# A change to a kernel

A Trainium2 kernel in raw Bass. Each change is traced through the code before it is run; then its result is given, and at the end why.

## The inputs

From the reference program:

~~~python
kernel_name = 'mk_decoder_preln_d2_seqx_r4_871ee4'
~~~

The reference program's inputs, by name, type and shape:

~~~text
x: float32 [8, 100, 256]
ctx_1024: float32 [8, 361, 256]
mask_BxS2_ik1: int32 [8, 361]
mask_BxS2_bk0: bool [8, 361]
L0_attn_Wq: float32 [256, 256]
L0_attn_bq: float32 [256]
L0_attn_Wk: float32 [256, 256]
L0_attn_bk: float32 [256]
L0_attn_Wv: float32 [256, 256]
L0_attn_bv: float32 [256]
L0_attn_Wo: float32 [256, 256]
L0_attn_bo: float32 [256]
L0_attn_pos_emb: float32 [1, 16, 250]
L0_xattn_Wq: float32 [256, 256]
L0_xattn_bq: float32 [256]
L0_xattn_Wk: float32 [256, 256]
L0_xattn_bk: float32 [256]
L0_xattn_Wv: float32 [256, 256]
L0_xattn_bv: float32 [256]
L0_ffn_Wr: float32 [256, 8]
L0_ffn_br: float32 [8]
L0_ffn_W1: float32 [8, 256, 256]
L0_ffn_b1: float32 [8, 256]
L0_ffn_W2: float32 [8, 256, 256]
L0_ffn_b2: float32 [8, 256]
L1_attn_W_aiv: float32 [256, 3072]
L1_attn_decay_bias: float32 [1024]
L1_attn_W_mix: float32 [1024, 256]
L1_attn_b_mix: float32 [256]
L1_xattn_Wq: float32 [256, 256]
L1_xattn_bq: float32 [256]
L1_xattn_Wk: float32 [256, 256]
L1_xattn_bk: float32 [256]
L1_xattn_Wv: float32 [256, 256]
L1_xattn_bv: float32 [256]
L1_xattn_Wo: float32 [256, 256]
L1_xattn_bo: float32 [256]
L1_ffn_weight: float32 [256, 256]
~~~

## The kernel

This version passes the check below. Parts that the changes do not touch are left out, as marked.

~~~python
from contextlib import ExitStack
import numpy as np
import concourse.bass as bass
from concourse import mybir
F32 = mybir.dt.float32
BF16 = mybir.dt.bfloat16
I32 = mybir.dt.int32
U32 = mybir.dt.uint32
U8 = mybir.dt.uint8
ALU = mybir.AluOpType
ACT = mybir.ActivationFunctionType
AX = mybir.AxisListType
B, T, D = 8, 100, 256
S = 361
H, DK = 16, 16
E = 8
N = B * T
CAP = N // E
P = 128
KT = D // P
HH = P // DK
G = 2
GB = B // G
GC = GB * T
EPS = 1e-5
MASKED = -1e30
REC = 1024
RT = REC // P
CHUNK = 64
TP = T + 1
FLOOR = 1e-10
NPOS = B + 1
SJ = [(0, 121), (121, 121), (242, 119)]
NJ = len(SJ)
PARTS = [(0, 0), (0, 1), (0, 2), (1, 0), (1, 1), (2, 0)]
ROW_MASK = len(PARTS) * DK
ROW_MAX = ROW_MASK + 1
KROWS = ROW_MAX + 3
HG = 4
VW = DK + 1
KSLOTS = 4
PSLOTS = 4
C_BQ0, C_BK0, C_BV0, C_BQX, C_BK1, C_BQ1, C_BV1, C_DEC, C_B1 = 0, 2, 4, 6, 8, 10, 12, 14, 22
NCB = C_B1 + 2 * E
R_BO0, R_BVX, R_BMIX, R_BO1 = range(4)
ROWBIAS = {0: R_BO0, 1: R_BVX, 3: R_BMIX, 4: R_BO1}
NBLOCKS = 6
def build(nc, a, out):
    ctx = ExitStack()
    with ctx:
        def sb(name, shape, dt=F32):
            return ctx.enter_context(nc.sbuf_tensor(name, shape, dt))
        def sem(name):
            return ctx.enter_context(nc.semaphore(name))
        def dram(name, shape, dt=F32):
            return nc.dram_tensor(name, shape, dt, kind="Internal").ap()
        PS = [ctx.enter_context(nc.psum_tensor(f"bank{i}", [P, 512], F32)) for i in range(8)]
        X = sb("X", [T, B, D])
        XN = sb("XN", [T, B, D])
        XT = sb("XT", [P, KT, N])
        identf = sb("identf", [P, P])
        identb = sb("identb", [P, P], BF16)
        onesf = sb("onesf", [P, P])
        onesb = sb("onesb", [P, P], BF16)
        tri = sb("tri", [T, T], BF16)
        selb = sb("selb", [B, B, T], BF16)
        negn = sb("negn", [P, B])
        ev8 = sb("ev8", [T, B, E])
        mhalf = sb("mhalf", [T, GB])
        zrow = sb("zrow", [T, D])
        CB = sb("CB", [P, NCB])
        RB = sb("RB", [T, 4, D])
        BR = sb("BR", [T, E])
# ... lines 74 to 76 left out
        DD = sb("DD", [P, B])
        CF = sb("CF", [P, NPOS])
        MW = 24 + HH + 24
        M = sb("M", [P, MW])
        PEM = sb("PEM", [P, NPOS, MW])
        SELT = sb("SELT", [P, B * KT, P])
        W0 = sb("W0", [P, 4, KT, D])
        WMIX = W0[:].rearrange("p a k d -> p (a k) d")
        WX = sb("WX", [P, 3, KT, D])
        WQK = sb("WQK", [P, KT, D])
        W4 = sb("W4", [P, 4, KT, D])
        WR = sb("WR", [P, KT, E])
        WF = sb("WF", [P, KT, D])
        WN = sb("WN", [P, KT, D])
        fs = sb("fs", [P, 4])
        st6 = sb("st6", [T, B, 6])
        mv = sb("mv", [T, B, 2])
        ve = sb("ve", [T, B])
        rstd = sb("rstd", [T, B])
        mki = sb("mki", [B, S], I32)
        mkx = sb("mkx", [B, S], BF16)
        mk8 = sb("mk8", [B, S], U8)
        mk4 = sb("mk4", [B, S], BF16)
        CT = sb("CT", [P, KT, B * S])
        small = sb("small", [T, 14 * B * E])
        RA = sb("RA", [P, 8200])
        RBG = sb("RBG", [P, 2 * 3 * REC])
        RC = sb("RC", [P, 6500])
        RV = sb("RV", [P, B * NJ * H * VW])
        def part(region, at, *dims, dt=F32):
            n = int(np.prod(dims))
            words = n if dt != BF16 else (n + 1) // 2
            v = region[:, at:at + words]
            if dt != F32:
                v = v.bitcast(dt)
            names = "abcd"[:len(dims)]
            if len(dims) > 1:
                v = v.rearrange("p (" + " ".join(names) + ") -> p " + " ".join(names),
                                **dict(zip(names, dims)))
            return v
# ... lines 117 to 119 left out
        KP = [part(RA, 5124 + 1083 * i, 3, KT, S, dt=BF16) for i in range(2)]
        PB = [part(RC, 800 * i, B, T) for i in range(5)]
        GA = part(RC, 4000, B, T)
        AC = part(RC, 4800, B, T)
        AL = part(RC, 5600, B, T)
        MX = part(RC, 6400, T)
        RS = part(RA, 7290, T)
        QKV = [part(RV, 1600 * i, KT, N) for i in range(3)]
        CN = part(RBG, 0, NJ, B, D)
        QK = part(RC, 0, KT, N)
        PX = [part(RC, 1600 + 364 * i, S) for i in range(2)]
        PT1 = [part(RC, 2400 + 300 * i, NJ, T) for i in range(2)]
        PC = part(RC, 3000, KT, N)
        W1 = part(RA, 0, E, KT, D)
        W2 = part(RA, 4096, E, KT, D)
        HT = [part(RC, 200 * i, KT, CAP) for i in range(2)]
        EO = part(RC, 400, E, D)
        B2 = part(RC, 2448, E, D)
        WA = part(RBG, 0, KT, 3 * REC)
        DEC = part(RA, 0, RT, B, TP)
        UU = part(RC, 0, RT, B, TP)
        CTF = CT[:].rearrange("p k s -> p (k s)")
        SQ = [part(CTF, 808 * i, B, TP) for i in range(4)]
        CD = part(CTF, 808 * 4, B, TP)
        BT = [part(CTF, 808 * (5 + i), B, TP) for i in range(2)]
        V4 = part(RV, 0, B * NJ, H, VW)
        KS = [part(r, H * S // 2 * i, H, S, dt=BF16) for r in (RA, RBG) for i in range(2)]
        QS = part(RC, 0, H, N, dt=BF16)
        P4 = [part(CTF, 1600 * i, H * T) for i in range(3)] + [
            part(SELT[:].rearrange("p a b -> p (a b)"), 0, H * T)]
        QW = part(CTF, 4800, KT, GC)
        QP = part(WX[:].rearrange("p a k d -> p (a k d)"), 0, 3, KT, GC, dt=BF16)
        NM = sb("NM", [T, 2, H])
        NP = sb("NP", [T, 2, 3, H], BF16)
        NT = [sb(f"NT{i}", [3 * H, T], BF16) for i in range(2)]
        OS = part(WQK[:].rearrange("p k d -> p (k d)"), 0, HG * T)
        RC4 = sb("RC4", [T, H])
        ON = zrow[:].rearrange("p (h d) -> p h d", h=H)
        OT = [part(PEM[:].rearrange("p n x -> p (n x)"), KT * T * i, KT, T) for i in range(2)]
        def tiny(i, n=B * E):
            return small[:, i * B * E:i * B * E + n]
        def tbe(i):
            return tiny(i).rearrange("p (b e) -> p b e", b=B)
        def tb(i):
            return tiny(i, B)
# ... lines 165 to 170 left out
        ld_x = [sem(f"ld_x{g}") for g in range(G)]
# ... lines 172 to 187 left out
        consts = sem("consts")
        dve_link = sem("dve_link")
        act_link = sem("act_link")
        pool_link = sem("pool_link")
        var_ready = sem("var_ready")
        rstd_ready = sem("rstd_ready")
        xn_ready = sem("xn_ready")
        xn_tr = sem("xn_tr")
# ... lines 196 to 198 left out
        x_new = sem("x_new")
# ... lines 200 to 258 left out
        mx_mm = sem("mx_mm")
        mx_out = sem("mx_out")
        np_ready = sem("np_ready")
        np_tr = sem("np_tr")
        np_out = sem("np_out")
        st_mm = sem("st_mm")
        st_exp = sem("st_exp")
        pv_mm = sem("pv_mm")
        pv_zero = sem("pv_zero")
        os_out = sem("os_out")
        os_tr = sem("os_tr")
        on_ready = sem("on_ready")
        on_tr = sem("on_tr")
        ot_out = sem("ot_out")
        class Link:
            def __init__(self, eng, semaphore):
                self.eng, self.sem, self.n = eng, semaphore, 0
            def __call__(self, ins):
                self.n += 1
                ins.then_inc(self.sem, 1)
                self.eng.wait_ge(self.sem, self.n)
        SIDE = ([("qk", 0)] + [("k", b) for b in range(5)] + [("f", 0), ("v", 0)]
                + [x for i in range(3) for x in (("k", 5 + i), ("v", 1 + i))]
                + [("v", b) for b in range(4, B)])
        SIDE_AT = {"qkv": 1, "prod4": 2, "prod8": 3, "prod12": 4, "prod16": 5, "ln1": 8,
                   "b1_1": 9, "b1_2": 10, "b1_3": 11, "b1_4": 12, "b1_6": 13, "b1_7": 14,
                   "ln2": 15, "route": 18}
        def side_items(point, done):
            n = SIDE_AT.get(point, 0)
            items = list(range(done[0], n))
            done[0] = max(done[0], n)
            return items
        UNITS = [(s, k) for odd in range(2) for k in range(KT) for s in range(odd, B, 2)]
        POOL_UNITS = [u for u in range(len(UNITS)) if u % 4 == 3]
        DVE_UNITS = [u for u in range(len(UNITS)) if u % 4 != 3]
        PSLOT = {u: i % 3 for i, u in enumerate(DVE_UNITS)} | {u: 3 + i % 2 for i, u in enumerate(POOL_UNITS)}
        SUM_POOL = [u for u in range(2 * B) if u % 3 == 1]
        SUM_DVE = [u for u in range(2 * B) if u % 3 != 1]
        SSLOT = {u: i % 3 for i, u in enumerate(SUM_DVE)} | {u: 3 + i % 2 for i, u in enumerate(SUM_POOL)}
        def run_block4(maxima=None, parts_tr=None, scores=None, weighted=None, sums_tr=None, out_tr=None,
                       out_mm=None, exps=None, parts_out=None, ot_evac=None, row_max=None, os_evac=None,
                       normalise=None, add=None):
            def call(f, *args):
                if f is not None:
                    f(*args)
            units = HG * NJ
            for i in range(B + 4):
                for h in range(H):
                    if i < B:
                        call(maxima, i, h)
                        call(row_max, i, h)
                    b = i - 3
                    if 0 <= b < B:
                        if h == 1:
                            call(weighted, b, NJ - 1)
                            call(os_evac, b)
                        if h == 3:
                            call(sums_tr, b)
                            call(normalise, b)
                        if h == 7:
                            call(out_tr, b)
                            call(ot_evac, b)
                        if h == 9:
                            call(out_mm, b)
                            call(add, b)
                    if h == 5 and 0 <= i - 1 < B:
                        call(parts_tr, i - 1)
                        call(parts_out, i - 1)
                    b = i - 2
                    if 0 <= b < B:
                        for u in range(h * units // H, (h + 1) * units // H):
                            call(scores, b, u)
                            call(exps, b, u)
                            if u == 6:
                                call(weighted, b, 0)
                            if u == 10:
                                call(weighted, b, 1)
        def y_before(L):
            return B * (L - (1 if L > 2 else 0))
        def sum_keys(dve, v, u, used, done_sem):
            dve.wait_ge(used, u + 1)
            v.tensor_reduce(O0[:, u % KT, (u // KT) * T:(u // KT) * T + T],
                            PB[SSLOT[u]].rearrange("p s t -> p t s"), AX.X, ALU.add).then_inc(done_sem, 1)
        block = ctx.enter_context(nc.Block())
        @block.sync
        def _(sp):
            xd = a["x"].rearrange("b t d -> t b d")
            for g in range(G):
                sp.dma_start(X[:, GB * g:GB * g + GB, :], xd[:, GB * g:GB * g + GB, :]).then_inc(ld_x[g], 16)
            sp.dma_start(CB[:], a["colbias"]).then_inc(ld["cb"], 16)
            def weights(dst, names, s):
                for i, n in enumerate(names):
                    sp.dma_start(dst[:, i], a[n].rearrange("(k p) n -> p k n", p=P)).then_inc(s, 16)
# ... lines 352 to 395 left out
            def load_keys(b):
                s = b % KSLOTS
                for r, (kp, _) in enumerate(PARTS):
                    sp.dma_start(KS[s][DK * r:DK * r + DK], k_parts[kp, :, b, :].rearrange(heads, d=DK)
                                 ).then_inc(ks_ld[s], 16)
                sp.dma_start(KS[s][ROW_MASK:ROW_MASK + 1],
                             mask_d[b:b + 1].unsqueeze(1).broadcast_to([1, H, S])).then_inc(ks_ld[s], 16)
                ones = ones_d.rearrange("a b -> (a b)")[0:S].unsqueeze(0).unsqueeze(0)
                sp.dma_start(KS[s][ROW_MAX:KROWS], ones.broadcast_to([3, H, S])).then_inc(ks_ld[s], 16)
# ... lines 405 to 425 left out
            for b in range(B):
                sp.wait_ge(np_out, b + 1)
                for i in range(3):
                    sp.dma_start(QS[ROW_MAX + i:ROW_MAX + i + 1, :, b * T:b * T + T],
                                 NT[b % 2][H * i:H * i + H]).then_inc(nm_ld[b % 2], 16)
                if b >= 1 and b - 1 + KSLOTS < B:
                    sp.wait_ge(st_mm, HG * NJ * b)
                    load_keys(b - 1 + KSLOTS)
            for b in range(B):
                sp.wait_ge(x_new, B * (NBLOCKS - 1) + b + 1)
                sp.dma_start(out[b], X[:, b, :]).then_inc(out_st, 16)
            sp.wait_ge(out_st, 16 * B)
            sp.wait_ge(zero_st, 16)
        @block.gpsimd
        def _(pool):
            gp = nc.gpsimd
            link = Link(pool, pool_link)
            NQ = ALU.not_equal
            gp.memset(onesb[:], 1.0)
            gp.memset(mhalf[:], -0.5)
            link(gp.memset(identf[:], 0.0))
            link(gp.affine_select(out=identf[:], in_=identf[:], compare_op=NQ, fill=1.0, base=0,
                                  pattern=[[-1, P]], channel_multiplier=1))
            link(gp.memset(zrow[:], 0.0))
            gp.memset(onesf[:], 1.0).then_inc(consts, 1)
            link(gp.memset(M[:], 1.0))
            link(gp.affine_select(out=M[:], in_=M[:], compare_op=ALU.is_ge, fill=0.0, base=DK * 24,
# ... lines 453 to 455 left out
            gp.iota(negn[:], pattern=[[-1, B]], base=0, channel_multiplier=0,
                    allow_small_or_imprecise_dtypes=True).then_inc(consts, 1)
            pool.wait_ge(ld["pe"], 16)
            link(gp.tensor_tensor(DD[:], PE9[:, 1:NPOS], PE9[:, 0:B], ALU.subtract))
            gp.tensor_copy(CF[:, 0:1], PE9[:, 0:1])
            gp.tensor_copy(CF[:, 1:2], DD[:, 0:1])
            link(gp.tensor_tensor(CF[:, 2:NPOS], DD[:, 1:B], DD[:, 0:B - 1], ALU.subtract))
            gp.tensor_tensor(PEM[:], M[:].unsqueeze(1).broadcast_to([P, NPOS, MW]),
                             CF[:].unsqueeze(2).broadcast_to([P, NPOS, MW]), ALU.mult
                             ).then_inc(consts, 1)
            link(gp.memset(SELT[:], 0.0))
            sv = SELT[:].rearrange("p u (h d) -> p u h d", h=HH)
# ... lines 468 to 470 left out
            def bias(L):
                if L in ROWBIAS:
                    pool.wait_ge(xn_ready, B * L + B)
                    pool.wait_ge(ld["rows"], 32)
                    gp.tensor_tensor(X[:], X[:], RB[:, ROWBIAS[L]].unsqueeze(1).broadcast_to([T, B, D]),
                                     ALU.add).then_inc(bias_added, 1)
            def rsqrt(L):
                for g in range(G):
                    pool.wait_ge(var_ready, G * L + g + 1)
                    gp.tensor_tensor(rstd[:, GB * g:GB * g + GB], ve[:, GB * g:GB * g + GB], mhalf[:],
                                     ALU.pow).then_inc(rstd_ready, 1)
            def split_key(b):
                if b >= 2:
                    pool.wait_ge(k_st[b % 2], 16 * 3 * (b // 2))
                pool.wait_ge(side_out, SIDE.index(("k", b)) + 1)
                link(gp.tensor_tensor(K32, K32, KP[b % 2][:, 0], ALU.subtract))
                link(gp.tensor_copy(KP[b % 2][:, 1], K32))
                gp.tensor_tensor(KP[b % 2][:, 2], K32, KP[b % 2][:, 1], ALU.subtract).then_inc(k_split, 1)
            rsqrt(0)
            pool.wait_ge(qkv_out, 8)
            q0, k0 = QKV[1], QKV[0]
            for i, u in enumerate(POOL_UNITS):
                s, k = UNITS[u]
                if i >= 2:
                    pool.wait_ge(prod_used, POOL_UNITS[i - 2] + 1)
                gp.tensor_tensor(PB[PSLOT[u]], k0[:, k].rearrange("p (s t) -> p s t", s=B),
                                 q0[:, k, s * T:s * T + T].unsqueeze(1).broadcast_to([P, B, T]),
# ... lines 498 to 505 left out
            gp.tensor_copy(identb[:], identf[:])
            gp.iota(ev8[:], pattern=[[0, B], [-1, E]], base=E, channel_multiplier=0,
                    allow_small_or_imprecise_dtypes=True).then_inc(consts, 1)
            pool.wait_ge(ld["masks"], 32)
            gp.tensor_scalar(mkx[:], mki[:], 0, MASKED, ALU.is_equal, ALU.mult).then_inc(masks_ready, 1)
            gp.tensor_scalar(mk4[:], mk8[:], 0, MASKED, ALU.is_equal, ALU.mult).then_inc(masks_ready, 1)
            for b in range(4):
                split_key(b)
            for i, u in enumerate(SUM_POOL):
                s, k = u // KT, u % KT
                w = PB[SSLOT[u]].rearrange("p s t -> p (s t)")
                pool.wait_ge(spread_used, u + 1)
                for n in (4 * T, 2 * T):
                    link(gp.tensor_tensor(w[:, 0:n], w[:, 0:n], w[:, n:2 * n], ALU.add))
                gp.tensor_tensor(O0[:, k, s * T:s * T + T], w[:, 0:T], w[:, T:2 * T], ALU.add
                                 ).then_inc(sum_pool, 1)
            rsqrt(1)
            pool.wait_ge(spread_used, 2 * B)
            gp.memset(V4[:, :, :, DK:VW], 1.0).then_inc(v_ones, 1)
            split_key(4)
            bias(1)
            for b in range(5, B):
                split_key(b)
            rsqrt(2)
            pool.wait_ge(slots_ready, 1)
            pool.wait_ge(zero_st, 16)
            for b in range(B):
                pool.wait_ge(xg_ready, b + 1)
                gp.indirect_dma_start(
                    slots_in, bass.IndirectOffsetOnAxis(ap=tb(11).bitcast(U32)[:, b:b + 1], axis=0),
                    XN[:, b, :], None, bounds_check=N - 1, oob_is_err=False).then_inc(scat, 16)
            pool.wait_ge(eo_st, 16 * E // 2)
            pool.wait_ge(xst_ready, 4)
            for b in range(B):
                gp.indirect_dma_start(
# ... lines 541 to 543 left out
            rsqrt(3)
            pool.wait_ge(side_mm, len(SIDE))
            gp.memset(DEC[:, :, :, 0:1], 0.0)
            gp.memset(UU[:, :, :, 0:1], 0.0)
# ... lines 548 to 552 left out
            for j in range(RT):
                pool.wait_ge(clamped, j + 1)
                if j >= 4:
                    pool.wait_ge(u_done, j - 3)
                gp.tensor_tensor(SQ[j % 4], DEC[:, j], DEC[:, j], ALU.mult).then_inc(squares, 1)
            rsqrt(4)
            bias(4)
            for b in range(B):
                i = b % 2
                pool.wait_ge(mx_out, H * (b + 1))
                if b >= 2:
                    pool.wait_ge(np_tr, b - 1)
                link(gp.tensor_copy(NP[:, i, 0], NM[:, i]))
                link(gp.tensor_tensor(NM[:, i], NM[:, i], NP[:, i, 0], ALU.subtract))
                link(gp.tensor_copy(NP[:, i, 1], NM[:, i]))
                gp.tensor_tensor(NP[:, i, 2], NM[:, i], NP[:, i, 1], ALU.subtract).then_inc(np_ready, 1)
            rsqrt(5)
        @block.scalar
        def _(act):
# ... lines 572 to 574 left out
            def xt_out(tr, first, ready):
                for g in range(G):
                    act.wait_ge(tr, first + g + 1)
                    for k in range(KT):
                        sc.activation(XT[:, k, GC * g:GC * g + GC], PS[2 * g + k][:, 0:GC], ACT.Copy
                                      ).then_inc(ready, 1)
# ... lines 581 to 702 left out
                sc.activation(QP[:, 0, m], PS[4 + m][:, 0:GC], ACT.Identity, bias=BQ4[:, m:m + 1],
                              scale=1 / 4).then_inc(q4_out, 1)
            def exps(b, u):
                w = NJ * HG * b + u
                j, g = u // HG, u % HG
                slot = (NJ * b + j) % PSLOTS
                act.wait_ge(st_mm, w + 1)
                if NJ * b + j >= PSLOTS and g == 0:
                    act.wait_ge(pv_mm, NJ * b + j - PSLOTS + 1)
                n = SJ[j][1]
                sc.activation(P4[slot][0:n, g * HG * T:(g + 1) * HG * T], PS[2 + w % 3][0:n, 0:HG * T],
                              ACT.Exp).then_inc(st_exp, 1)
            def parts_out(b):
                act.wait_ge(np_tr, b + 1)
                if b >= 2:
                    act.wait_ge(nm_ld[b % 2], 16 * 3 * (b // 2))
                sc.activation(NT[b % 2][:], PS[7][:].bitcast(BF16)[0:3 * H, 0:T], ACT.Copy).then_inc(np_out, 1)
            def ot_evac(b):
                act.wait_ge(on_tr, b + 1)
                if b >= 2:
                    act.wait_ge(y_mm, y_before(4) + b - 1)
                for k in range(KT):
                    c = C_BV1 + k
                    ins = sc.activation(OT[b % 2][:, k], PS[7][:, 256 + k * T:256 + (k + 1) * T], ACT.Identity,
                                        bias=CB[:, c:c + 1])
                ins.then_inc(ot_out, 1)
            run_block4(exps=exps, parts_out=parts_out, ot_evac=ot_evac)
            xt_out(xn_tr, 5 * G, xt_ready)
        @block.tensor
        def _(pe):
            mm = nc.tensor.matmul
            done = [0]
            def transposes(src, ready, first, tr):
                for g in range(G):
                    for j in range(GB):
                        b = GB * g + j
                        if first is not None:
                            pe.wait_ge(ready, first + b + 1)
                        for k in range(KT):
                            ins = nc.tensor.transpose(PS[2 * g + k][:, j * T:j * T + T],
                                                      src[:, b, k * P:(k + 1) * P], identf[0:T, 0:T])
                    ins.then_inc(tr, 1)
            def project(r, lhs, rhs, bank):
                if bank is None:
                    bank = PS[4 + r % 2]
                    if r >= 2:
                        pe.wait_ge(x_new, r - 1)
                for k in range(KT):
                    ins = mm(bank[0:T, 0:D], lhs(k), rhs(k), start=(k == 0), stop=(k == KT - 1))
                ins.then_inc(y_mm, 1)
# ... lines 753 to 959 left out
            for j in range(RT):
                pe.wait_ge(state, j + 1)
                for b in range(B):
                    ins = mm(PS[b][0:T, 0:D], UU[:, j, b, 1:TP], WMIX[:, j, :], start=(j == 0),
                             stop=(j == RT - 1))
                    if j == RT - 1:
                        ins.then_inc(y_mm, 1)
            pe.wait_ge(x_new, 3 * B + 4)
            transposes(XN, xn_ready, 4 * B, xn_tr)
            pe.wait_ge(x_new, 4 * B)
            for i in range(4):
                g, m = i // 2, i % 2
# ... lines 972 to 977 left out
                ins.then_inc(q4_mm, 1)
            pe.wait_ge(q4_out, 4)
            pe.wait_ge(pv_zero, 1)
            pe.wait_ge(qs_one, 16)
            pe.wait_ge(xt_ready, 5 * KT * G)
            def maxima(b, h):
                if h == 0:
                    pe.wait_ge(ks_ld[b % KSLOTS], 16 * 8 * (b // KSLOTS + 1))
                    pe.wait_ge(qs_ld[b // GB], 16 * 6)
                w = H * b + h
                if w >= 2:
                    pe.wait_ge(mx_out, w - 1)
                mm(PS[w % 2][0:T, 0:S], QS[0:ROW_MAX, h, b * T:b * T + T], KS[b % KSLOTS][0:ROW_MAX, h, :],
                   start=True, stop=True).then_inc(mx_mm, 1)
            def parts_tr(b):
                pe.wait_ge(np_ready, b + 1)
                if b >= 1:
                    pe.wait_ge(np_out, b)
                if b >= 3:
                    pe.wait_ge(ot_out, b - 2)
                nc.tensor.transpose(PS[7][:].bitcast(BF16)[0:3 * H, 0:T],
                                    NP[:, b % 2].rearrange("p i h -> p (i h)"), identb[0:T, 0:T]
                                    ).then_inc(np_tr, 1)
            def scores(b, u):
                j, g = u // HG, u % HG
                s0, n = SJ[j]
                w = NJ * HG * b + u
                if u == 0:
                    pe.wait_ge(nm_ld[b % 2], 16 * 3 * (b // 2 + 1))
                if w >= 3:
                    pe.wait_ge(st_exp, w - 2)
                for c in range(HG):
                    h = HG * g + c
                    ins = mm(PS[2 + w % 3][0:n, c * T:c * T + T], KS[b % KSLOTS][0:KROWS, h, s0:s0 + n],
                             QS[0:KROWS, h, b * T:b * T + T], start=True, stop=True)
                ins.then_inc(st_mm, 1)
            def weighted(b, j):
                n = SJ[j][1]
                if j == 0 and b >= 1:
                    pe.wait_ge(os_out, b)
                pe.wait_ge(st_exp, NJ * HG * b + HG * (j + 1))
                for g in range(HG):
                    for c in range(4):
                        h = HG * g + c
                        ins = mm(PS[5][32 * c:32 * c + VW, g * T:g * T + T], V4[0:n, NJ * b + j, h, :],
                                 P4[(NJ * b + j) % PSLOTS][0:n, h * T:h * T + T],
                                 start=(j == 0 and g == 0), stop=(j == NJ - 1), skip_group_check=True)
                ins.then_inc(pv_mm, 1)
            def sums_tr(b):
                pe.wait_ge(os_out, b + 1)
                if b >= 1:
                    pe.wait_ge(x_new, 4 * B + b)
                for g in range(HG):
                    ins = nc.tensor.transpose(PS[6][0:T, g * P:(g + 1) * P], OS[:, g * T:g * T + T], identf[:])
                ins.then_inc(os_tr, 1)
            def out_tr(b):
                pe.wait_ge(on_ready, b + 1)
                if b >= 1:
                    pe.wait_ge(ot_out, b)
                pe.wait_ge(np_out, min(B, b + 3))
                for k in range(KT):
                    ins = nc.tensor.transpose(PS[7][:, 256 + k * T:256 + (k + 1) * T],
                                              zrow[:][:, k * P:(k + 1) * P],
                                              identf[0:T, 0:T])
                ins.then_inc(on_tr, 1)
            def out_mm(b):
                pe.wait_ge(ot_out, b + 1)
                project(4 * B + b, lambda k: OT[b % 2][:, k], lambda k: W4[:, 3, k, :], PS[6])
            run_block4(maxima=maxima, parts_tr=parts_tr, scores=scores, weighted=weighted,
                       sums_tr=sums_tr, out_tr=out_tr, out_mm=out_mm)
            transposes(XN, xn_ready, 5 * B, xn_tr)
            pe.wait_ge(wf_ready, 1)
            for b in range(B):
                pe.wait_ge(xt_ready, 5 * KT * G + KT * (b // GB + 1))
                if b < 2:
                    pe.wait_ge(x_new, 5 * B)
                project(5 * B + b, lambda k: XT[:, k, b * T:b * T + T], lambda k: WN[:, k, :], None)
        @block.vector
        def _(dve):
            v = nc.vector
            link = Link(dve, dve_link)
            def stats(L, g):
                sl = slice(GB * g, GB * g + GB)
                if L == 0:
                    dve.wait_ge(ld_x[g], 16)
                else:
                    dve.wait_ge(x_new, B * (L - 1) + GB * (g + 1))
                for b in range(GB * g, GB * g + GB):
                    ins = v.bn_stats(st6[:, b], X[:, b])
                link(ins)
                for b in range(GB * g, GB * g + GB):
                    ins = v.bn_aggr(mv[:, b], st6[:, b])
                link(ins)
                v.tensor_scalar(ve[:, sl], mv[:, sl, 1], EPS, None, ALU.add).then_inc(var_ready, 1)
            def norm(L, g):
                dve.wait_ge(rstd_ready, G * L + g + 1)
                for b in range(GB * g, GB * g + GB):
                    v.tensor_scalar(XN[:, b], X[:, b], mv[:, b, 0:1], rstd[:, b:b + 1], ALU.subtract, ALU.mult
                                    ).then_inc(xn_ready, 1)
            def after(L, b):
                if L + 1 >= NBLOCKS:
                    return
                if b == 3:
                    stats(L + 1, 0)
                if b == 5:
                    norm(L + 1, 0)
                if b == 7:
                    stats(L + 1, 1)
                    norm(L + 1, 1)
            def add(L, b, bank):
                dve.wait_ge(y_mm, y_before(L) + b + 1)
                if b == 0:
                    dve.wait_ge(bias_added, sum(l in ROWBIAS for l in range(L + 1)))
                v.tensor_tensor(X[:, b], X[:, b], bank[0:T, 0:D], ALU.add).then_inc(x_new, 1)
                after(L, b)
            stats(0, 0)
            stats(0, 1)
            norm(0, 0)
            norm(0, 1)
            dve.wait_ge(qkv_out, 8)
            dve.wait_ge(consts, 1)
            q0, k0, v0 = QKV[1], QKV[0], QKV[2]
            for i, u in enumerate(DVE_UNITS):
# ... lines 1101 to 1106 left out
            dve.wait_ge(ld["wf"], 16)
            v.tensor_reduce(fs[:, 3:4], WF[:], AX.XY, ALU.add, apply_absolute_value=True).then_inc(asum, 1)
            dve.wait_ge(gates, 1)
            for s in range(B - 2, -1, -1):
# ... lines 1111 to 1116 left out
            def coef(n, keys):
                bank, c0 = (PS[2], n * T) if n < 5 else (PS[3], (n - 5) * T)
                return bank[:, c0:c0 + T].unsqueeze(1).broadcast_to([P, keys, T])
# ... lines 1120 to 1194 left out
            RL, DF, EX, OH, VM = tbe(5), tbe(2), tbe(3), tbe(6), tbe(7)
# ... lines 1196 to 1215 left out
            GATE, POS, KEEP, SL = tb(1), tb(4), tb(10), tb(13)
# ... lines 1217 to 1241 left out
            def flat(t):
                return t.rearrange("p b t -> p (b t)")
            def inputs(j):
                dve.wait_ge(roots, j + 1)
                v.scalar_tensor_tensor(out=flat(UU[:, j]), in0=flat(SQ[j % 4]), scalar=1e-4, in1=flat(UU[:, j]),
                                       op0=ALU.max, op1=ALU.mult).then_inc(u_done, 1)
                dve.wait_ge(u_done, j + 1)
                v.tensor_tensor_scan(flat(UU[:, j]), flat(DEC[:, j]), flat(UU[:, j]), 0.0, ALU.mult, ALU.add
                                     ).then_inc(state, 1)
# ... lines 1251 to 1277 left out
            for b in range(B):
                add(3, b, PS[b])
            dve.wait_ge(x_new, 4 * B)
            for g in range(G):
                dve.wait_ge(q4_out, 2 * g + 2)
                link(v.tensor_tensor(QW, QW, QP[:, 0], ALU.subtract))
                link(v.tensor_copy(QP[:, 1], QW))
                v.tensor_tensor(QP[:, 2], QW, QP[:, 1], ALU.subtract).then_inc(q4_split, 1)
            v.memset(PS[5][:], 0.0).then_inc(pv_zero, 1)
            def row_max(b, h):
                w = H * b + h
                dve.wait_ge(mx_mm, w + 1)
                if h == 0 and b >= 2:
                    dve.wait_ge(np_ready, b - 1)
                v.tensor_reduce(NM[:, b % 2, h:h + 1], PS[w % 2][0:T, 0:S], AX.X, ALU.max, negate=True
                                ).then_inc(mx_out, 1)
            def os_evac(b):
                dve.wait_ge(pv_mm, NJ * (b + 1))
                if b >= 1:
                    dve.wait_ge(os_tr, b)
                v.tensor_copy(OS, PS[5][:, 0:HG * T]).then_inc(os_out, 1)
            def normalise(b):
                dve.wait_ge(os_tr, b + 1)
                if b >= 1:
                    dve.wait_ge(on_tr, b)
                o = PS[6][0:T, :].rearrange("p (h w) -> p h w", h=H)
                link(v.reciprocal(RC4[:], o[:, :, DK]))
                v.tensor_tensor(ON, o[:, :, 0:DK], RC4[:].unsqueeze(2).broadcast_to([T, H, DK]), ALU.mult
                                ).then_inc(on_ready, 1)
            run_block4(row_max=row_max, os_evac=os_evac, normalise=normalise,
                       add=lambda b: add(4, b, PS[6]))
            for b in range(B):
                add(5, b, PS[4 + b % 2])
_OUT = (B, T, D)
def kernel(**inputs):
# ... lines 1313 to 1316 left out
    def cols(v):
        return v.reshape(-1, P).T
# ... lines 1319 to 1336 left out
    for n, v in laid.items():
        v = np.ascontiguousarray(v)
        arrays["in_" + n] = v
        aps[n] = nc.dram_tensor("in_" + n, v.shape, mybir.dt.from_np(v.dtype), kind="ExternalInput").ap()
    out = nc.dram_tensor("out_x", _OUT, F32, kind="ExternalOutput").ap()
# ... lines 1342 to 1345 left out
~~~

## The check

Each version is built for the chip and then run in the instruction-level simulator with its race detector on. The run must end, and the outputs must be finite and agree with the reference within bounds. A version can fail by a data race, a semaphore race, a deadlock, NaN or inf, wrong values, a read of memory that it has not written, or a refusal by the build. The simulator fills memory that was never written with NaN and refuses most reads of bytes that still belong to an earlier tile.

## Change 1, to the kernel above

~~~diff
--- before.py
+++ after.py
@@ -54,7 +54,8 @@
             return ctx.enter_context(nc.semaphore(name))
         def dram(name, shape, dt=F32):
             return nc.dram_tensor(name, shape, dt, kind="Internal").ap()
-        PS = [ctx.enter_context(nc.psum_tensor(f"bank{i}", [P, 512], F32)) for i in range(8)]
+        PP = [ctx.enter_context(nc.psum_tensor(f"banks{i}", [P, 2, 512], F32)) for i in range(4)]
+        PS = [PP[i // 2][:, i % 2] for i in range(8)]
         X = sb("X", [T, B, D])
         XN = sb("XN", [T, B, D])
         XT = sb("XT", [P, KT, N])
@@ -65,8 +66,10 @@
         tri = sb("tri", [T, T], BF16)
         selb = sb("selb", [B, B, T], BF16)
         negn = sb("negn", [P, B])
+        PICK = sb("PICK", [P, HG * VW])
         ev8 = sb("ev8", [T, B, E])
         mhalf = sb("mhalf", [T, GB])
+        ve = sb("ve", [T, B])
         zrow = sb("zrow", [T, D])
         CB = sb("CB", [P, NCB])
         RB = sb("RB", [T, 4, D])
@@ -91,7 +94,6 @@
         fs = sb("fs", [P, 4])
         st6 = sb("st6", [T, B, 6])
         mv = sb("mv", [T, B, 2])
-        ve = sb("ve", [T, B])
         rstd = sb("rstd", [T, B])
         mki = sb("mki", [B, S], I32)
         mkx = sb("mkx", [B, S], BF16)
@@ -152,6 +154,9 @@
         NM = sb("NM", [T, 2, H])
         NP = sb("NP", [T, 2, 3, H], BF16)
         NT = [sb(f"NT{i}", [3 * H, T], BF16) for i in range(2)]
+        ONT = PS[7][:, 0:KT * T].rearrange("p (k t) -> p k t", k=KT)
+        Y4 = PS[7][:, KT * T:KT * T + D]
+        NPT = PS[7][0:3 * H, 460:460 + T // 2].bitcast(BF16)
         OS = part(WQK[:].rearrange("p k d -> p (k d)"), 0, HG * T)
         RC4 = sb("RC4", [T, H])
         ON = zrow[:].rearrange("p (h d) -> p h d", h=H)
@@ -189,6 +194,8 @@
         dve_link = sem("dve_link")
         act_link = sem("act_link")
         pool_link = sem("pool_link")
+        stats_done = sem("stats_done")
+        aggregated = sem("aggregated")
         var_ready = sem("var_ready")
         rstd_ready = sem("rstd_ready")
         xn_ready = sem("xn_ready")
@@ -295,44 +302,27 @@
         SUM_POOL = [u for u in range(2 * B) if u % 3 == 1]
         SUM_DVE = [u for u in range(2 * B) if u % 3 != 1]
         SSLOT = {u: i % 3 for i, u in enumerate(SUM_DVE)} | {u: 3 + i % 2 for i, u in enumerate(SUM_POOL)}
-        def run_block4(maxima=None, parts_tr=None, scores=None, weighted=None, sums_tr=None, out_tr=None,
-                       out_mm=None, exps=None, parts_out=None, ot_evac=None, row_max=None, os_evac=None,
-                       normalise=None, add=None):
-            def call(f, *args):
-                if f is not None:
-                    f(*args)
-            units = HG * NJ
-            for i in range(B + 4):
-                for h in range(H):
-                    if i < B:
-                        call(maxima, i, h)
-                        call(row_max, i, h)
-                    b = i - 3
-                    if 0 <= b < B:
-                        if h == 1:
-                            call(weighted, b, NJ - 1)
-                            call(os_evac, b)
-                        if h == 3:
-                            call(sums_tr, b)
-                            call(normalise, b)
-                        if h == 7:
-                            call(out_tr, b)
-                            call(ot_evac, b)
-                        if h == 9:
-                            call(out_mm, b)
-                            call(add, b)
-                    if h == 5 and 0 <= i - 1 < B:
-                        call(parts_tr, i - 1)
-                        call(parts_out, i - 1)
-                    b = i - 2
-                    if 0 <= b < B:
-                        for u in range(h * units // H, (h + 1) * units // H):
-                            call(scores, b, u)
-                            call(exps, b, u)
-                            if u == 6:
-                                call(weighted, b, 0)
-                            if u == 10:
-                                call(weighted, b, 1)
+        PAIRS = H // 2
+        UNITS4 = HG * NJ
+        def unit_step(u):
+            return PAIRS * u // UNITS4
+        PLAN = ([("maxima", i, i) for i in range(PAIRS)] + [("row_max", i, i) for i in range(PAIRS)]
+                + [("parts", 10, 0)]
+                + [("scores", 13 + unit_step(u), u) for u in range(UNITS4)]
+                + [("weighted", 15 + unit_step(u), u) for u in range(UNITS4)]
+                + [("os_evac", 22, 0), ("sums_tr", 24, 0), ("normalise", 25, 0), ("out_tr", 26, 0),
+                   ("out_mm", 27, 0), ("add", 28, 0)])
+        PLAN_END = PAIRS * (B - 1) + 29
+        ORDER = ("sums_tr", "out_tr", "out_mm", "parts", "maxima", "row_max", "normalise", "add", "scores",
+                 "weighted", "os_evac")
+        def run_block4(**parts):
+            for step in range(PLAN_END):
+                for name in ORDER:
+                    if name in parts:
+                        for n, at, x in PLAN:
+                            b = (step - at) // PAIRS
+                            if n == name and (step - at) % PAIRS == 0 and 0 <= b < B:
+                                parts[name](b, x)
         def y_before(L):
             return B * (L - (1 if L > 2 else 0))
         def sum_keys(dve, v, u, used, done_sem):
@@ -441,8 +431,8 @@
             gp = nc.gpsimd
             link = Link(pool, pool_link)
             NQ = ALU.not_equal
+            gp.memset(mhalf[:], -0.5)
             gp.memset(onesb[:], 1.0)
-            gp.memset(mhalf[:], -0.5)
             link(gp.memset(identf[:], 0.0))
             link(gp.affine_select(out=identf[:], in_=identf[:], compare_op=NQ, fill=1.0, base=0,
                                   pattern=[[-1, P]], channel_multiplier=1))
@@ -506,6 +496,11 @@
             gp.tensor_copy(identb[:], identf[:])
             gp.iota(ev8[:], pattern=[[0, B], [-1, E]], base=E, channel_multiplier=0,
                     allow_small_or_imprecise_dtypes=True).then_inc(consts, 1)
+            link(gp.memset(PICK[:], 0.0))
+            pv = PICK[:].rearrange("p (c w) -> p c w", c=HG)
+            gp.affine_select(out=pv, in_=pv, compare_op=NQ, fill=1.0, base=0,
+                             pattern=[[-32, HG], [-1, VW]], channel_multiplier=1
+                             ).then_inc(consts, 1)
             pool.wait_ge(ld["masks"], 32)
             gp.tensor_scalar(mkx[:], mki[:], 0, MASKED, ALU.is_equal, ALU.mult).then_inc(masks_ready, 1)
             gp.tensor_scalar(mk4[:], mk8[:], 0, MASKED, ALU.is_equal, ALU.mult).then_inc(masks_ready, 1)
@@ -559,7 +554,7 @@
             bias(4)
             for b in range(B):
                 i = b % 2
-                pool.wait_ge(mx_out, H * (b + 1))
+                pool.wait_ge(mx_out, PAIRS * (b + 1))
                 if b >= 2:
                     pool.wait_ge(np_tr, b - 1)
                 link(gp.tensor_copy(NP[:, i, 0], NM[:, i]))
@@ -703,30 +698,34 @@
                 sc.activation(QP[:, 0, m], PS[4 + m][:, 0:GC], ACT.Identity, bias=BQ4[:, m:m + 1],
                               scale=1 / 4).then_inc(q4_out, 1)
             def exps(b, u):
-                w = NJ * HG * b + u
+                w = UNITS4 * b + u
                 j, g = u // HG, u % HG
                 slot = (NJ * b + j) % PSLOTS
                 act.wait_ge(st_mm, w + 1)
                 if NJ * b + j >= PSLOTS and g == 0:
-                    act.wait_ge(pv_mm, NJ * b + j - PSLOTS + 1)
+                    act.wait_ge(pv_mm, HG * (NJ * b + j - PSLOTS + 1))
                 n = SJ[j][1]
-                sc.activation(P4[slot][0:n, g * HG * T:(g + 1) * HG * T], PS[2 + w % 3][0:n, 0:HG * T],
+                sc.activation(P4[slot][0:n, g * HG * T:(g + 1) * HG * T], PS[4 + w % 2][0:n, 0:HG * T],
                               ACT.Exp).then_inc(st_exp, 1)
-            def parts_out(b):
+            def parts_out(b, _):
                 act.wait_ge(np_tr, b + 1)
                 if b >= 2:
                     act.wait_ge(nm_ld[b % 2], 16 * 3 * (b // 2))
-                sc.activation(NT[b % 2][:], PS[7][:].bitcast(BF16)[0:3 * H, 0:T], ACT.Copy).then_inc(np_out, 1)
-            def ot_evac(b):
+                sc.activation(NT[b % 2][:], NPT, ACT.Copy).then_inc(np_out, 1)
+            def os_evac(b, _):
+                act.wait_ge(pv_mm, UNITS4 * (b + 1))
+                if b >= 1:
+                    act.wait_ge(os_tr, b)
+                sc.activation(OS, PS[6][:, 0:HG * T], ACT.Copy).then_inc(os_out, 1)
+            def ot_evac(b, _):
                 act.wait_ge(on_tr, b + 1)
                 if b >= 2:
                     act.wait_ge(y_mm, y_before(4) + b - 1)
                 for k in range(KT):
                     c = C_BV1 + k
-                    ins = sc.activation(OT[b % 2][:, k], PS[7][:, 256 + k * T:256 + (k + 1) * T], ACT.Identity,
-                                        bias=CB[:, c:c + 1])
+                    ins = sc.activation(OT[b % 2][:, k], ONT[:, k], ACT.Identity, bias=CB[:, c:c + 1])
                 ins.then_inc(ot_out, 1)
-            run_block4(exps=exps, parts_out=parts_out, ot_evac=ot_evac)
+            run_block4(scores=exps, parts=parts_out, os_evac=os_evac, out_tr=ot_evac)
             xt_out(xn_tr, 5 * G, xt_ready)
         @block.tensor
         def _(pe):
@@ -978,72 +977,69 @@
                 ins.then_inc(q4_mm, 1)
             pe.wait_ge(q4_out, 4)
             pe.wait_ge(pv_zero, 1)
+            pe.wait_ge(consts, 6)
             pe.wait_ge(qs_one, 16)
             pe.wait_ge(xt_ready, 5 * KT * G)
-            def maxima(b, h):
-                if h == 0:
+            def maxima(b, i):
+                if i == 0:
                     pe.wait_ge(ks_ld[b % KSLOTS], 16 * 8 * (b // KSLOTS + 1))
                     pe.wait_ge(qs_ld[b // GB], 16 * 6)
-                w = H * b + h
+                w = PAIRS * b + i
                 if w >= 2:
                     pe.wait_ge(mx_out, w - 1)
-                mm(PS[w % 2][0:T, 0:S], QS[0:ROW_MAX, h, b * T:b * T + T], KS[b % KSLOTS][0:ROW_MAX, h, :],
-                   start=True, stop=True).then_inc(mx_mm, 1)
-            def parts_tr(b):
+                for c in range(2):
+                    h = 2 * i + c
+                    ins = mm(PP[w % 2][0:T, c, 0:S], QS[0:ROW_MAX, h, b * T:b * T + T],
+                             KS[b % KSLOTS][0:ROW_MAX, h, :], start=True, stop=True)
+                ins.then_inc(mx_mm, 1)
+            def parts_tr(b, _):
                 pe.wait_ge(np_ready, b + 1)
                 if b >= 1:
                     pe.wait_ge(np_out, b)
-                if b >= 3:
-                    pe.wait_ge(ot_out, b - 2)
-                nc.tensor.transpose(PS[7][:].bitcast(BF16)[0:3 * H, 0:T],
-                                    NP[:, b % 2].rearrange("p i h -> p (i h)"), identb[0:T, 0:T]
+                nc.tensor.transpose(NPT, NP[:, b % 2].rearrange("p i h -> p (i h)"), identb[0:T, 0:T]
                                     ).then_inc(np_tr, 1)
             def scores(b, u):
                 j, g = u // HG, u % HG
                 s0, n = SJ[j]
-                w = NJ * HG * b + u
+                w = UNITS4 * b + u
                 if u == 0:
                     pe.wait_ge(nm_ld[b % 2], 16 * 3 * (b // 2 + 1))
-                if w >= 3:
-                    pe.wait_ge(st_exp, w - 2)
+                if w >= 2:
+                    pe.wait_ge(st_exp, w - 1)
                 for c in range(HG):
                     h = HG * g + c
-                    ins = mm(PS[2 + w % 3][0:n, c * T:c * T + T], KS[b % KSLOTS][0:KROWS, h, s0:s0 + n],
+                    ins = mm(PS[4 + w % 2][0:n, c * T:c * T + T], KS[b % KSLOTS][0:KROWS, h, s0:s0 + n],
                              QS[0:KROWS, h, b * T:b * T + T], start=True, stop=True)
                 ins.then_inc(st_mm, 1)
-            def weighted(b, j):
+            def weighted(b, u):
+                j, g = u // HG, u % HG
                 n = SJ[j][1]
-                if j == 0 and b >= 1:
+                if u == 0 and b >= 1:
                     pe.wait_ge(os_out, b)
-                pe.wait_ge(st_exp, NJ * HG * b + HG * (j + 1))
-                for g in range(HG):
-                    for c in range(4):
-                        h = HG * g + c
-                        ins = mm(PS[5][32 * c:32 * c + VW, g * T:g * T + T], V4[0:n, NJ * b + j, h, :],
-                                 P4[(NJ * b + j) % PSLOTS][0:n, h * T:h * T + T],
-                                 start=(j == 0 and g == 0), stop=(j == NJ - 1), skip_group_check=True)
+                pe.wait_ge(st_exp, UNITS4 * b + u + 1)
+                for c in range(4):
+                    h = HG * g + c
+                    ins = mm(PS[6][32 * c:32 * c + VW, g * T:g * T + T], V4[0:n, NJ * b + j, h, :],
+                             P4[(NJ * b + j) % PSLOTS][0:n, h * T:h * T + T],
+                             start=(u == 0), stop=(j == NJ - 1), skip_group_check=True)
                 ins.then_inc(pv_mm, 1)
-            def sums_tr(b):
+            def sums_tr(b, _):
                 pe.wait_ge(os_out, b + 1)
                 if b >= 1:
                     pe.wait_ge(x_new, 4 * B + b)
                 for g in range(HG):
-                    ins = nc.tensor.transpose(PS[6][0:T, g * P:(g + 1) * P], OS[:, g * T:g * T + T], identf[:])
+                    ins = mm(PS[7][0:T, g * HG * VW:(g + 1) * HG * VW], OS[:, g * T:g * T + T], PICK[:],
+                             start=True, stop=True)
                 ins.then_inc(os_tr, 1)
-            def out_tr(b):
+            def out_tr(b, _):
                 pe.wait_ge(on_ready, b + 1)
-                if b >= 1:
-                    pe.wait_ge(ot_out, b)
-                pe.wait_ge(np_out, min(B, b + 3))
                 for k in range(KT):
-                    ins = nc.tensor.transpose(PS[7][:, 256 + k * T:256 + (k + 1) * T],
-                                              zrow[:][:, k * P:(k + 1) * P],
-                                              identf[0:T, 0:T])
+                    ins = nc.tensor.transpose(ONT[:, k], zrow[:][:, k * P:(k + 1) * P], identf[0:T, 0:T])
                 ins.then_inc(on_tr, 1)
-            def out_mm(b):
+            def out_mm(b, _):
                 pe.wait_ge(ot_out, b + 1)
-                project(4 * B + b, lambda k: OT[b % 2][:, k], lambda k: W4[:, 3, k, :], PS[6])
-            run_block4(maxima=maxima, parts_tr=parts_tr, scores=scores, weighted=weighted,
+                project(4 * B + b, lambda k: OT[b % 2][:, k], lambda k: W4[:, 3, k, :], Y4)
+            run_block4(maxima=maxima, parts=parts_tr, scores=scores, weighted=weighted,
                        sums_tr=sums_tr, out_tr=out_tr, out_mm=out_mm)
             transposes(XN, xn_ready, 5 * B, xn_tr)
             pe.wait_ge(wf_ready, 1)
@@ -1056,18 +1052,18 @@
         def _(dve):
             v = nc.vector
             link = Link(dve, dve_link)
-            def stats(L, g):
+            def stats(L, b):
+                if L == 0:
+                    dve.wait_ge(ld_x[b // GB], 16)
+                else:
+                    dve.wait_ge(x_new, B * (L - 1) + b + 1)
+                v.bn_stats(st6[:, b], X[:, b]).then_inc(stats_done, 1)
+            def aggregate(L, b):
+                dve.wait_ge(stats_done, B * L + b + 1)
+                v.bn_aggr(mv[:, b], st6[:, b]).then_inc(aggregated, 1)
+            def variance(L, g):
                 sl = slice(GB * g, GB * g + GB)
-                if L == 0:
-                    dve.wait_ge(ld_x[g], 16)
-                else:
-                    dve.wait_ge(x_new, B * (L - 1) + GB * (g + 1))
-                for b in range(GB * g, GB * g + GB):
-                    ins = v.bn_stats(st6[:, b], X[:, b])
-                link(ins)
-                for b in range(GB * g, GB * g + GB):
-                    ins = v.bn_aggr(mv[:, b], st6[:, b])
-                link(ins)
+                dve.wait_ge(aggregated, B * L + GB * (g + 1))
                 v.tensor_scalar(ve[:, sl], mv[:, sl, 1], EPS, None, ALU.add).then_inc(var_ready, 1)
             def norm(L, g):
                 dve.wait_ge(rstd_ready, G * L + g + 1)
@@ -1077,12 +1073,19 @@
             def after(L, b):
                 if L + 1 >= NBLOCKS:
                     return
-                if b == 3:
-                    stats(L + 1, 0)
-                if b == 5:
+                if b >= 1:
+                    stats(L + 1, b - 1)
+                if b >= 2:
+                    aggregate(L + 1, b - 2)
+                if b == GB + 1:
+                    variance(L + 1, 0)
+                if b == B - 2:
                     norm(L + 1, 0)
-                if b == 7:
-                    stats(L + 1, 1)
+                if b == B - 1:
+                    stats(L + 1, b)
+                    aggregate(L + 1, b - 1)
+                    aggregate(L + 1, b)
+                    variance(L + 1, 1)
                     norm(L + 1, 1)
             def add(L, b, bank):
                 dve.wait_ge(y_mm, y_before(L) + b + 1)
@@ -1090,8 +1093,12 @@
                     dve.wait_ge(bias_added, sum(l in ROWBIAS for l in range(L + 1)))
                 v.tensor_tensor(X[:, b], X[:, b], bank[0:T, 0:D], ALU.add).then_inc(x_new, 1)
                 after(L, b)
-            stats(0, 0)
-            stats(0, 1)
+            for g in range(G):
+                for b in range(GB * g, GB * g + GB):
+                    stats(0, b)
+                for b in range(GB * g, GB * g + GB):
+                    aggregate(0, b)
+                variance(0, g)
             norm(0, 0)
             norm(0, 1)
             dve.wait_ge(qkv_out, 8)
@@ -1283,29 +1290,23 @@
                 link(v.tensor_tensor(QW, QW, QP[:, 0], ALU.subtract))
                 link(v.tensor_copy(QP[:, 1], QW))
                 v.tensor_tensor(QP[:, 2], QW, QP[:, 1], ALU.subtract).then_inc(q4_split, 1)
-            v.memset(PS[5][:], 0.0).then_inc(pv_zero, 1)
-            def row_max(b, h):
-                w = H * b + h
+            v.memset(PS[6], 0.0).then_inc(pv_zero, 1)
+            def row_max(b, i):
+                w = PAIRS * b + i
                 dve.wait_ge(mx_mm, w + 1)
-                if h == 0 and b >= 2:
+                if i == 0 and b >= 2:
                     dve.wait_ge(np_ready, b - 1)
-                v.tensor_reduce(NM[:, b % 2, h:h + 1], PS[w % 2][0:T, 0:S], AX.X, ALU.max, negate=True
+                v.tensor_reduce(NM[:, b % 2, 2 * i:2 * i + 2], PP[w % 2][0:T, :, 0:S], AX.X, ALU.max, negate=True
                                 ).then_inc(mx_out, 1)
-            def os_evac(b):
-                dve.wait_ge(pv_mm, NJ * (b + 1))
-                if b >= 1:
-                    dve.wait_ge(os_tr, b)
-                v.tensor_copy(OS, PS[5][:, 0:HG * T]).then_inc(os_out, 1)
-            def normalise(b):
+            def normalise(b, _):
                 dve.wait_ge(os_tr, b + 1)
                 if b >= 1:
                     dve.wait_ge(on_tr, b)
-                o = PS[6][0:T, :].rearrange("p (h w) -> p h w", h=H)
+                o = PS[7][0:T, 0:H * VW].rearrange("p (h w) -> p h w", h=H)
                 link(v.reciprocal(RC4[:], o[:, :, DK]))
                 v.tensor_tensor(ON, o[:, :, 0:DK], RC4[:].unsqueeze(2).broadcast_to([T, H, DK]), ALU.mult
                                 ).then_inc(on_ready, 1)
-            run_block4(row_max=row_max, os_evac=os_evac, normalise=normalise,
-                       add=lambda b: add(4, b, PS[6]))
+            run_block4(row_max=row_max, normalise=normalise, add=lambda b, _: add(4, b, Y4))
             for b in range(B):
                 add(5, b, PS[4 + b % 2])
 _OUT = (B, T, D)
~~~

### Trace

1. Hunks in order.
- `PS` becomes views of four two-bank tensors `PP`.
- `PICK` is added and `ve` moves.
- `ONT`, `Y4` and `NPT` are three column ranges of bank 7.
- Semaphores `stats_done` and `aggregated` are new.
- `run_block4` is driven by `PLAN` and `ORDER`.
- Pool: the `mhalf` memset moves, `PICK` is built with a `consts` increment, and the `mx_out` count uses `PAIRS`.
- ScalarE: exps read banks 4/5, `parts_out` reads `NPT`, `os_evac` arrives here, and `ot_evac` reads `ONT`.
- TensorE: maxima run in pairs on banks 0–3, scores use 4/5, weighted uses 6, and sums, transposes and projection use 7. Several waits are removed.
- VectorE: statistics are split per b, `row_max` works per pair, and `normalise` and `add` read bank 7.

2. Are the banks valid? Each `PP` is 2×512 fp32 = 4 KiB, so four fill the eight banks. `PS[5]` is `PP[2][:, 1]`. Each paired maxima matmul writes 361 columns into its own bank. `row_max` reads [100,2,361] and yields [100,2] into `NM[:, b % 2, 2 * i:2 * i + 2]`, which fits. Reads across PSUM banks by one instruction are allowed.

3. Pair reuse. w=2 waits `mx_out` ≥ 1, the reduction of w=0, before rewriting `PP[0]`. w=63 waits 62, the reduction of w=61. Pool waits 8(b+1), matching eight increments per b. `NM` reuse at b=2 waits `np_ready` ≥ 1. These counts close.

4. Is `PICK` right and written? The fill of 1.0 lands where p − 32c − w = 0, so column 17c+w selects row 32c+w. Each product is [100,68], and four of them fill columns 0–271, which `normalise` reads as 16×17. Rows outside 32c..32c+16 hold zeros from `v.memset(PS[6], 0.0)`, so no NaN multiplies a zero. PE waits `consts` ≥ 6. Printed increments are `onesf`, `negn`, `PEM`, `ev8` and `PICK`, which is five; the sixth would lie in left-out Pool lines, so the total cannot be confirmed from the print.

5. Weighted accumulation. u=0 uses start on each c, clearing bank 6 in quadrant c. u=1..3 write other columns with clear bits and overwrite. u=4..11 accumulate. The next b waits `os_out` ≥ b. `exps` at b=1, j=1 has index 4 and waits `pv_mm` ≥ 4, meaning index 0 is finished. With four increments per index, the factor `HG` is correct.

6. Could the schedule deadlock? Scores(b,11) is at step 20+8b and weighted(b,11) at 22+8b. `os_evac(b)` is at 22+8b and `sums_tr(b)` at 24+8b. Weighted(b+1,0) at 23+8b needs `os_out` b+1, supplied on ACT at 22+8b. `os_evac(b)` needs `os_tr` ≥ b, from step 16+8b. SP loads keys b+3 after `st_mm` 12b, reached at step 12+8b, before maxima(b+3,0) at 24+8b. No cycle appears.

7. Statistics. `after(L,5)` has run aggregates 0..3, and variance waits `aggregated` ≥ 8(L+1)+4. At b=7, stats 6, aggregate 5, stats 7, aggregates 6 and 7, then variance 1 follow. Each DVE read-after-write has its own wait. This closes.

8. Bank 7, the bytes. `ONT` is 0–199, `Y4` 200–455, `NPT` 460–509 and sums 0–271. Sums overlap `ONT` and `Y4`. `sums_tr(b)` waits `x_new` ≥ 4B+b, the previous add, and `out_mm(b-1)` already waited `ot_out` ≥ b. Bytes are ordered.

9. Bank 7, the bank itself. The Trainium skill's PSUM page states that two engines on one bank × quadrant collide even at disjoint columns, reads included, so the guard must be by bank. The old `parts_tr` had `pe.wait_ge(ot_out, b - 2)` and the old `out_tr` had `pe.wait_ge(np_out, min(B, b + 3))`, though their columns were disjoint. Both are gone. Does anything replace them?

10. For `sums_tr(b)`: parts(b+1) is at step 18+8b. ACT issues `parts_out(b+1)` before `os_evac(b)` at 22+8b, and `sums_tr` waits `os_out` ≥ b+1. ACT's FIFO queue puts that read first. Closed for this pair.

11. For step 26+8b, take b=0. `ORDER` places `out_tr` before `parts`, so PE issues `out_tr(0)`, increments `on_tr`, then reaches `parts_tr(2)`. That waits `np_ready` ≥ 3 and `np_out` ≥ 2. `np_ready` 3 depends on `mx_out` ≥ 24, whose last row_max is at step 23, and neither count depends on `ot_evac(0)`. ACT starts `ot_evac(0)` on `on_tr` ≥ 1, reading bank 7 on 128 partitions. PE may write `NPT` on partitions 0–47 of the same bank during it. No wait orders the two.

12. The next step is tighter. ACT issues `ot_evac(0)` then `parts_out(2)`, which waits `np_tr` ≥ 3 and `nm_ld[0]` ≥ 48, both able to be met already. PE's next bank 7 write is `out_mm(0)` at step 27, after only `ot_out` ≥ 1. That count arrives just as ACT turns to `parts_out(2)`. PE writes `Y4` on partitions 0–99 while ACT reads `NPT` on 0–47, both in bank 7 quadrants 0 and 1. `project` with an explicit bank adds no wait, and `np_out` ≥ 3 is not waited until `parts_tr(3)` at step 34 or, transitively, `sums_tr(1)` at 32.

13. A middle trip, b=3, repeats it: `out_tr(3)` and `parts_tr(5)` at step 50, `out_mm(3)` at 51. For b=6 and 7 no parts remain. The pattern occurs for b=0..5. `add(b)` on DVE can likewise read bank 7 beside `parts_out(b+2)` on ACT.

14. Remaining places. Block 5 transposes use banks 0–3, whose last reductions are covered by `np_ready` ≥ 8. Final projections use banks 4/5, whose exps are covered by weighted's `st_exp` waits. Neither adds a fault.

15. Ranking. The first fault expected is on bank 7: `parts_tr(2)` against `ot_evac(0)`, then `out_mm(0)` against `parts_out(2)`. Dataflow values, counts and progress otherwise look sound. The forecast is a PSUM bank conflict reported as a race; the remaining doubt is whether unordered accesses to disjoint columns are flagged in this timing.

Verdict before the run: it fails with a data race (chance of passing: 27 in 100).

### Result

The version failed with a data race.

~~~text
PsumBankConflict: PSUM bank conflict (core 0): Activation READ(banks3) and the earlier PE WRITE(banks3) both use PSUM bank 7, partitions 0-31, and nothing orders them: the earlier instruction is PE instruction #996 and engine Activation is only synchronized with PE instructions through #995.
Prior Instruction I-2612 :  PE Matmult wait:S[np_out]>=2 out=[dt.bfloat16@banks3_set+1944:[[2048, 48], [1, 100]]] in=[dt.bfloat16@identb_set:[[128, 100], [1, 100]], dt.bfloat16@NP_set:[[96, 100], [1, 48]]] start_tensor_calc=True stop_tensor_calc=True is_transpose=True tile_size=(128, 64) tile_position=(0, 0)  update:S[np_tr]++1
Current Instruction I-1008 : ACT Activation wait:S[on_tr]>=1 out=[dt.float32@PEM_set:[[504, 128], [1, 100]]] in=[dt.float32@banks3_set+512:[[1024, 128], [1, 100]], dt.float32@CB_set+12:[[38, 128], [1, 1]], 1, 0] func=ActivationFunctionType.Identity 
~~~

## Trying a fix

Step 11 found it: PE #996, waiting `np_out` ≥ 2, is `parts_tr(2)`, while `ot_evac(0)` waits `on_tr` ≥ 1, reaching only #995. The repair needs completion waits both there and in `out_mm`, where step 12's same slip leaves `parts_out(2)` exposed.

~~~diff
--- before.py
+++ after.py
@@ -997,4 +997,6 @@
                 if b >= 1:
                     pe.wait_ge(np_out, b)
+                if b >= 2:
+                    pe.wait_ge(ot_out, b - 1)
                 nc.tensor.transpose(NPT, NP[:, b % 2].rearrange("p i h -> p (i h)"), identb[0:T, 0:T]
                                     ).then_inc(np_tr, 1)
@@ -1039,4 +1041,5 @@
             def out_mm(b, _):
                 pe.wait_ge(ot_out, b + 1)
+                pe.wait_ge(np_out, min(B, b + 3))
                 project(4 * B + b, lambda k: OT[b % 2][:, k], lambda k: W4[:, 3, k, :], Y4)
             run_block4(maxima=maxima, parts=parts_tr, scores=scores, weighted=weighted,
~~~

`parts_tr(b)` now follows `ot_evac(b - 2)`, and `out_mm(b)` follows `parts_out(b + 2)`, which also orders the later `add(b)` read. The producers are already issued on PE, and ACT reaches `ot_evac` before `parts_out` in each shared step, so no wait cycle appears. `min(B, b + 3)` stops at eight for the last items. The chief risk is a later fault, after block 4, that the early stop hid. Chance of passing: 88 in 100.

The patched version passed the check.

The pass confirms that both waits complete without a deadlock and that no later fault was hidden; the patched version was not run on a chip. It cures the fault. Given up are two overlaps on bank 7: `parts_tr(b+2)` beside `ot_evac(b)`, and `out_mm(b)` beside `parts_out(b+2)`. The two waits were run together, so the need for the one in `out_mm` rests on the code alone.

## Why change 1 failed

The rule is in the message and in the Trainium skill's PSUM page: two engines on one bank and quadrant collide whatever the columns. That page measured error 1004 and wrong reads, so a run on a chip would be harmed if the accesses overlapped; it was not run here. Before the change, the `np_out` wait in `out_tr` held it until the copy of parts b+2 had ended, and the `ot_out` wait guarded `parts_tr`.

The trace in hindsight. The forecast was right. Steps 9 and 11 decided it. Step 12 has one false claim, "`np_out` ≥ 3 is not waited until `parts_tr(3)` at step 34 or, transitively, `sums_tr(1)` at 32". `scores(2,0)` at step 29 waits `nm_ld[0]` ≥ 96, and SP issues the last three of the six loads it counts only after `np_out` ≥ 3. `out_mm(0)` at step 27 still comes earlier, so the second fault stands by the code, though no run reported it; the patched version closes it with the `np_out` wait in `out_mm`. The last sentence of step 13 is false for b = 0..4: on DVE `add(b)` follows `row_max(b+3,4)`, which waits for `maxima(b+3,4)`. PE issues that after `scores(b+1,10)`, which waits for the `st_exp` count of `exps(b+1,8)`, and ACT runs that after `parts_out(b+2)`. The sentence holds for b = 5, where no maxima remain. The result settles step 15's doubt: disjoint columns are flagged. Step 4's `consts` ≥ 6 rested on left-out lines; the pass shows that the count is reached.

To carry over. When PSUM regions are repacked into one bank and waits are dropped, list every access to that bank by each engine and check that a wait, or a chain of waits and queue order, orders each cross-engine pair sharing a quadrant, even where columns are disjoint and program steps look apart.
